# A change to a kernel

A Trainium2 kernel in raw Bass. Each change is traced through the code before it is run; then its result is given, and at the end why.

## The inputs

From the reference program:

~~~python
kernel_name = 'mk_decoder_postln_d1_seqx_r8_4365b9'
~~~

The reference program's inputs, by name, type and shape:

~~~text
x: float32 [8, 128, 128]
ctx_1024: float32 [8, 77, 128]
L0_attn_w_qkv: float32 [128, 3072]
L0_attn_w_conv: float32 [16, 1, 13, 1]
L0_attn_w_fc: float32 [1024, 128]
L0_attn_b_fc: float32 [128]
L0_ffn_gate_w: float32 [128, 8]
L0_ffn_w1: float32 [8, 128, 512]
L0_ffn_b1: float32 [8, 512]
L0_ffn_w2: float32 [8, 512, 128]
L0_ffn_b2: float32 [8, 128]
~~~

## The kernel

This version passes the check below. Parts that the changes do not touch are left out, as marked.

~~~python
from contextlib import ExitStack
import concourse.bass as bass
from concourse import mybir
F32 = mybir.dt.float32
U32 = mybir.dt.uint32
ALU = mybir.AluOpType
ACT = mybir.ActivationFunctionType
AX_X = mybir.AxisListType.X
P = 128
B, N, D = 8, 128, 128
H, DH = 16, 64
M = 32
L = N // M
ITERS = 6
K = 13
S = 77
E, F = 8, 512
FK = F // P
PAIRS = H // 2
HG = H // 4
# ... lines 21 to 23 left out
NB = B * N // P + E - 1
EPS = 1e-5
# ... lines 26 to 32 left out
ROW = D + 2
NS = 4
LOADS = ((NS, 6), (6, NB))
# ... lines 36 to 42 stand in the diff
def cubic_factors():
    r = 4.0
    for _ in range(60):
# ... lines 46 to 48 left out
def program(nc, x, ctx_in, w_qkv, w_conv, w_fc, b_fc, gate_w, w1, b1, w2, b2, out):
    ctx = ExitStack()
    with ctx:
        def sb(name, shape, dtype=F32):
            return ctx.enter_context(nc.sbuf_tensor(name, shape, dtype))
        def sem(name):
            return ctx.enter_context(nc.semaphore(name))
        banks = ctx.enter_context(nc.psum_tensor("banks", [P, 8, BANK], F32))
        bank = [banks[:, i, :] for i in range(8)]
# ... lines 58 to 60 left out
        x_sb = sb("x_sb", [P, B, D])
# ... lines 62 to 80 left out
        ctxe = sb("ctxe", [S, B, DE])
        res = sb("res", [P, 2 * DE])
        ctxT = sb("ctxT", [P, B, S])
        xb = sb("xb", [P, B, D])
        gw = sb("gw", [P, E])
        b1T = sb("b1T", [P, E * FK])
        st = sb("st", [P, 1440])
        prio = sb("prio", [P, E])
# ... lines 89 to 95 stand in the diff
        expert_u = sb("expert_u", [1, NB], U32)
        number_u = sb("number_u", [P, NB], U32)
        xl = E3T[:, 1, 0:B * M]
        b1n = YT[0:E * FK, 0, 0:P]
        bfc = YT[:, 1, 0:D]
# ... lines 101 to 108 left out
        gx = v_flat[0:S, 0:1024].rearrange("p (b n) -> p b n", b=B)
        w2s = E3[:].rearrange("p b g n -> p (b g n)").rearrange("p (e k d) -> p e k d", e=E, k=FK)
        y = wqkv[:, 0:1024].rearrange("p (b d) -> p b d", b=B)
# ... lines 112 to 118 stand in the diff
        chosen = [A1[:].rearrange("p b h m -> p (b h m)")[:, BANK * n:BANK * n + NS * P] for n in range(2, 8)]
        chosen += [YT[:, n, 0:NS * P] for n in range(2)]
        qk_flat = qkl[:].rearrange("p a w c -> p (a w c)")
        xs = WT[:].rearrange("p w a d -> p (w a d)")[:, 0:NB * ROW].rearrange("p (j c) -> p j c", j=NB)
        xsT = qk_flat[:, 0:NB * P].rearrange("p (j t) -> p j t", j=NB)
        ys = qk_flat[:, NB * P:2 * NB * P].rearrange("p (j d) -> p j d", j=NB)
        w1b = gg_flat[:, 0:W1_SLOTS * F].rearrange("p (s f) -> p s f", s=W1_SLOTS)
        hT = gg_flat[:, 2048:2048 + 3 * F].rearrange("p (s c) -> p s c", s=3)
        yt = gg_flat[:, 4096:4096 + 4 * D].rearrange("p (s d) -> p s d", s=4)
        b2b = gg_flat[:, 5120:5120 + B2_SLOTS * D].rearrange("p (s d) -> p s d", s=B2_SLOTS)
# ... lines 129 to 135 left out
        ve, ac = sem("vector_step"), sem("scalar_step")
# ... lines 137 to 158 left out
        attn_mm, var_ready, std_ready, x1_ready = sem("attn_mm"), sem("var_ready"), sem("std_ready"), sem("x1_ready")
        x1T_mm, x1T_ready, cs_mm, gx_ready, xa_mm = (sem("x1T_mm"), sem("x1T_ready"), sem("cs_mm"), sem("gx_ready"),
                                                     sem("xa_mm"))
        x2_ready, res_ready, gsum_ready, gwc_ready = sem("x2_ready"), sem("res_ready"), sem("gsum_ready"), sem("gwc_ready")
        ctxg_mm, ctxe_ready, nmr_ready = sem("ctxg_mm"), sem("ctxe_ready"), sem("nmr_ready")
        gate_scaled, gate_exp, weight_ready = sem("gate_scaled"), sem("gate_exp"), sem("weight_ready")
        counting_ready, slot_no_ready, chosen_ready, sorted_mm = (sem("counting_ready"), sem("slot_no_ready"),
# ... lines 166 to 173 stand in the diff
        xsT_mm, xsT_ready = sem("xsT_mm"), sem("xsT_ready")
        up_mm, h_ready, down_mm, ys_ready = sem("up_mm"), sem("h_ready"), sem("down_mm"), sem("ys_ready")
        down_read, slot_var, slot_rstd, rows_sent = (sem("down_read"), sem("slot_var"), sem("slot_rstd"),
# ... lines 177 to 181 left out
        xs_dram = nc.dram_tensor("sorted_tokens", (NB * P, ROW), F32)
        toeplitz = bass.AP(padded, 0, [[1, P], [2 * P - 1, H], [1, N]])
        cols = {}
        at = 0
        for name, n in (("mx2", GROUPS), ("rs2", GROUPS), ("cs", GROUPS), ("rows", GROUPS), ("peak", 2), ("pk", 2),
# ... lines 187 to 194 stand in the diff
            cols[name] = (at, n)
            at += n
        assert at <= 1440
        def stat(name, lo=0, n=None):
            a, k = cols[name]
            return st[:, a + lo:a + lo + (k if n is None else n)]
        steps = ITERS * CH
        def expert_numbers(engine, lo, hi):
            _, values = nc.values_load_multi_w_load_instructions(expert_u[0:1, lo:hi], engines=[engine], min_val=0,
                                                                 max_val=E - 1)
            return list(values)
        def xa(n):
            return banks[:, XA_BANK[n]:XA_BANK[n] + 2, 0:2 * DE].rearrange("p k (b c) -> p k b c", b=2)
        def xa_of(b):
            return xa(b // HB)[:, b % HB // 2, b % 2, :]
# ... lines 210 to 219 left out
        def _(sp):
# ... lines 221 to 227 left out
            sp.dma_start(bfc, b_fc.rearrange("(a d) -> a d", a=1).broadcast_to([P, D])).then_inc(in_bfc, 16)
# ... lines 229 to 259 left out
            for n, (lo, hi) in enumerate(LOADS):
                sp.dma_start(xs[:, lo:hi, :], slot_rows(xs_dram)[:, lo:hi, :]).then_inc(xs_loaded[n], 16)
            for j in range(EARLY, EARLY + 2):
                second_bias(j)
            for j in range(EARLY + 2, NB):
# ... lines 265 to 267 left out
            sp.wait_ge(rows_sent, 16 * NB)
        @block.gpsimd
        def _(pool):
            nc.gpsimd.memset(stat("mhalf"), -0.5).then_inc(minus_half, 1)
            nc.gpsimd.memset(stat("carry", HB * E, E), 0.0).then_inc(pads_zero, 1)
# ... lines 273 to 280 left out
            nc.gpsimd.memset(ones[:], 1.0).then_inc(const_ready, 1)
            for e in range(E):
                nc.gpsimd.memset(prio[:, e:e + 1], float(E - e)).then_inc(const_ready, 1)
# ... lines 284 to 294 stand in the diff
                nc.gpsimd.memset(below[:, e, 0:e], 1.0).then_inc(route_const, 1)
            pool.wait_ge(taps_zero, 1)
            pool.wait_ge(in_taps, 16)
# ... lines 298 to 300 left out
            nc.gpsimd.tensor_scalar(tapr[:, P - 1:P], tapr[:, P - 1:P], 1.0, None, ALU.add).then_inc(taps_ready, 1)
            pool.wait_ge(ident_ready, 1)
            for q in range(4):
                eye = ident[quad(q), quad(q)]
                nc.gpsimd.tensor_scalar(eye_a[quad(q), :], eye, QA, None, ALU.mult).then_inc(const_ready, 1)
# ... lines 306 to 311 stand in the diff
            nc.gpsimd.tensor_tensor(xb[:], x_sb[:], bfc.unsqueeze(1).broadcast_to([P, B, D]), ALU.add
                                    ).then_inc(xb_ready, 1)
            pool.wait_ge(c_ready, 1)
            for n in range(2):
                nc.gpsimd.tensor_scalar(V[:, 16 * n:16 * n + 16, 1, :], A2[:, 16 * n:16 * n + 16], stat("c"), None,
                                        ALU.mult).then_inc(W0_ready, 1)
            for b in range(B):
                pool.wait_ge(rsum3, b + 1)
                nc.gpsimd.tensor_tensor(E3[:, b], E3[:, b], stat("r3", HG * b, HG).unsqueeze(2)
                                        .broadcast_to([P, HG, N]), ALU.mult).then_inc(attn3_ready, 1)
                pool.wait_ge(rsum1, b + 1)
                nc.gpsimd.tensor_tensor(A1[:, b], A1[:, b], stat("rs1", H * b, H).unsqueeze(2)
                                        .broadcast_to([P, H, M]), ALU.mult).then_inc(A1_ready, 1)
# ... lines 325 to 327 left out
            for n in range(NS):
                nc.gpsimd.tensor_scalar(slot_no[:, P * n:P * n + P], counting[:], float(P * n), None, ALU.add
# ... lines 330 to 335 left out
            def deviation(n):
                lo = HB * (n % 2)
                pool.wait_ge(var_ready, n + 1)
                nc.gpsimd.tensor_tensor(stat("rstd", lo, HB), stat("sd", lo, HB), stat("mhalf").broadcast_to([P, HB]),
                                        ALU.pow).then_inc(std_ready, 1)
            def sort_rows(n, lo, hi):
                pool.wait_ge(x2_ready, hi)
# ... lines 343 to 358 left out
                nc.gpsimd.tensor_tensor(stat("rstd", j, 1), stat("sd", j, 1), stat("mhalf"), ALU.pow
                                        ).then_inc(slot_rstd, 1)
            slot_deviation(0)
            for j in range(NB):
                if j + 1 < NB:
                    slot_deviation(j + 1)
                pool.wait_ge(number_ready, B + 1 + sum(j >= lo for lo, _ in LOADS))
# ... lines 366 to 371 left out
        def _(pe):
            mm, tr = nc.tensor.matmul, nc.tensor.transpose
# ... lines 374 to 441 left out
            def scale():
                pe.wait_ge(const_ready, 1)
                pe.wait_ge(cinv_ready, 1)
                mm(bank[3][:, 256:257], ones[:], stat("cinv")[0:1, :], start=True, stop=True).then_inc(c_mm, 1)
            def head_values(n, first, second):
                for p in range(4 * n, 4 * n + 4):
                    for w in range(2):
                        k = slice(DH * w, DH * w + DH)
                        c = P * (p % 4)
                        i = mm(bank[second if w else first][:, c:c + P], WT[k, 2, p, :], wfc[k, p, :],
                               start=True, stop=True)
                i.then_inc(NV_mm, 1)
            def first_contexts():
                for b in range(4):
                    i = tr(bank[0][:, S * b:S * b + S], ctxn[:, b, :], ident[0:S, 0:S])
                i.then_inc(ctxT_mm, 1)
            def small_transposes():
# ... lines 459 to 465 stand in the diff
            def squares(n):
                for g in range(16 * n, 16 * n + 16):
                    for q in range(4):
                        t = A2T[quad(q), g, :]
                        i = mm(bank[3 + n][quad(q), M * (g % 16):M * (g % 16) + M], t, t, start=True, stop=True)
                i.then_inc(P0_mm, 1)
# ... lines 472 to 481 left out
            for s in range(B + 5):
# ... lines 483 to 519 left out
                if 4 <= s < B + 4:
# ... lines 521 to 524 left out
                    mm(bank[0][:], x_sb[:, b, :], E3T[:, b % 2, :], start=True, stop=True).then_inc(YT_mm, 1)
# ... lines 526 to 624 left out
            halves = (range(0, B // 2), range(B // 2, B))
# ... lines 626 to 630 left out
            for b in halves[0]:
                attention_output(b)
            for b in halves[1]:
# ... lines 634 to 636 left out
            def transposed(src, ready, n, done):
                for b in halves[n]:
# ... lines 639 to 641 left out
            def context_scores(n):
                pe.wait_ge(x1T_ready, n + 1)
                for b in halves[n]:
                    i = mm(bank[2 + n][0:S, N * (b % 4):N * (b % 4) + N], ctxT[:, b, :], xTn[:, N * b:N * b + N],
                           start=True, stop=True)
                i.then_inc(cs_mm, 1)
# ... lines 648 to 659 stand in the diff
            def context_values(n):
                pe.wait_ge(gx_ready, n + 1)
                pe.wait_ge(ctxe_ready, 1)
                for b in halves[n]:
                    i = mm(xa_of(b), gx[:, b, :], ctxe[:, b, :], start=False, stop=(b % 2 == 1))
                i.then_inc(xa_mm, 1)
            width = (1 + HB) * E
            def earlier_half():
                for b in range(HB):
                    mm(bank[1][:, 0:width], ones_pp[:],
                       stat("gm0", (HB + b) * E, E).unsqueeze(1).broadcast_to([P, 1 + HB, E]), start=(b == 0), stop=False)
                pe.wait_ge(carry_ready, 1)
                mm(bank[1][:, 0:width], ones[:], stat("carry")[0:1, :], start=False, stop=False)
            def ranks(n):
                pe.wait_ge(sel_ready, n + 1)
                mm(bank[n][:, 0:width], before[:], stat(f"gm{n}", HB * E, width), start=(n == 0), stop=False)
                for k in range(1, 1 + HB):
                    i = mm(bank[n][:, 0:width], ones_pp[:], stat(f"gm{n}", (HB - k) * E, width),
                           start=False, stop=(k == HB))
                i.then_inc(rank_mm, 1)
            def sorted_cleared():
                pe.wait_ge(xs_zero, 1)
                pe.wait_ge(number_ready, B)
                for n in range(2):
                    mm(bank[2 + n][:, 0:2 * ROW], ones[:], xs[0:1, 0:2, :], start=True, stop=False)
            def sorted_rows(n):
                pe.wait_ge(weight_ready, n + 1)
                for b in halves[n]:
                    pe.wait_ge(x2_ready, b + 1)
                    pe.wait_ge(chosen_ready, b + 1)
                    for j in range(NS):
                        i = mm(bank[2 + j // 2][:, ROW * (j % 2):ROW * (j % 2) + ROW], chosen[b][:, P * j:P * j + P],
# ... lines 692 to 694 left out
            def keep_busy(n):
                for _ in range(n):
                    mm(bank[2][:, 0:P], ones_pp[:], ident[:], start=True, stop=True)
# ... lines 698 to 701 left out
            context_gates()
            residual(0)
# ... lines 704 to 711 stand in the diff
            ranks(1)
            keep_busy(3)
            sorted_cleared()
            sorted_rows(0)
            sorted_rows(1)
            def tokens_transposed(j):
                if j < NS:
                    pe.wait_ge(rows_stored[j // 2], 1)
                else:
                    pe.wait_ge(xs_loaded[sum(j >= lo for lo, _ in LOADS[1:])], 16)
                    pe.wait_ge(xsT_ready, j - 1)
                tr(bank[T_BANKS[j] if j < NS else 6 + j % 2][:, 0:P], xs[:, j, 0:D], ident[:]).then_inc(xsT_mm, 1)
            def down(j):
# ... lines 725 to 727 left out
                for k in range(FK):
                    i = mm(bank[4 + j % 2][:, 0:D], hT[:, j % 3, P * k:P * k + P], w2s[:, experts[j], k, :],
# ... lines 730 to 756 left out
        def _(act):
            for i in range(2):
                act.wait_ge(xl_ready, i + 1)
                nc.scalar.copy(xT[:, BANK * i:BANK * (i + 1)], bank[i][:]).then_inc(xT_ready, 1)
# ... lines 761 to 766 left out
            for p in range(1, PAIRS, 2):
                act.wait_ge(qkl_mm, p + 1)
                nc.scalar.copy(qkl[:, p], bank[QKL_BANKS[p]][:].rearrange("p (w c) -> p w c", w=2)).then_inc(qkl_odd, 1)
# ... lines 770 to 780 left out
            def head_values(n, first, second):
                act.wait_ge(NV_mm, n + 1)
                nc.scalar.copy(NV[:, 8 * n:8 * n + 8:2, :], bank[first][:].rearrange("p (a d) -> p a d", a=4)
                               ).then_inc(ac, 1)
                nc.scalar.copy(NV[:, 8 * n + 1:8 * n + 8:2, :], bank[second][:].rearrange("p (a d) -> p a d", a=4)
                               ).then_inc(NV_ready, 1)
            def contexts(n):
                act.wait_ge(ctxT_mm, n + 1)
                nc.scalar.copy(ctxT[:, 4 * n:4 * n + 4, :],
                               bank[7 * n][:, 0:4 * S].rearrange("p (a s) -> p a s", a=4)).then_inc(ctxT_ready, 1)
            def small_transposes():
                contexts(1)
                nc.scalar.copy(counting[:], bank[7][:, BANK - P:BANK]).then_inc(counting_ready, 1)
                nc.scalar.mul(gwc, bank[7][:, BANK - P - E:BANK - P], -1.0 / D).then_inc(gsum_ready, 1)
                nc.scalar.copy(b1T[:], bank[7][:, 4 * S:4 * S + E * FK]).then_inc(b1T_ready, 1)
# ... lines 796 to 803 left out
            for s in range(B + 5):
                if 4 <= s < B + 4:
                    act.wait_ge(YT_mm, s - 3)
                    nc.scalar.copy(YT[:, (s - 4) % 2, :], bank[0][:]).then_inc(YT_ready, 1)
                if s < B:
# ... lines 809 to 811 left out
                    for g in range(HG):
                        nc.scalar.activation(E3[:, s, g, :], bank[5 + s % 2][:, N * g:N * g + N], ACT.Exp,
                                             bias=stat("nm3", HG * s + g, 1), scale=DH ** -0.5 / L,
                                             accum_out=stat("s3", HG * s + g, 1)).then_inc(exp3_done, 1)
# ... lines 816 to 822 left out
                if s >= 5:
                    b = s - 5
                    act.wait_ge(R_mm, b + 1)
                    nc.scalar.copy(R[:, b], bank[3 + b % 2][:].rearrange("p (g d) -> p g d", g=HG)).then_inc(R_ready, 1)
            for k in range(steps):
# ... lines 828 to 836 left out
                if last:
                    nc.scalar.mul(V[:, GC * c:GC * c + GC, 1, :], ps[:, :, 1, :], 0.25).then_inc(V_ready, 1)
                else:
                    nc.scalar.mul(V[:, GC * c:GC * c + GC], ps, 0.25).then_inc(V_ready, 1)
            for b in range(1, B, 2):
                act.wait_ge(CT_mm, b + 1)
                nc.scalar.copy(CT[:, b], bank[4 + b % 4][:].rearrange("p (g n) -> p g n", g=HG)).then_inc(CT_odd, 1)
            def values(b):
                act.wait_ge(U_mm, b + 1)
                nc.scalar.copy(U[:, b], bank[b % 4][:].rearrange("p (g d) -> p g d", g=HG)).then_inc(U_scalar, 1)
            def transposed(n, done, ready):
                act.wait_ge(done, n + 1)
                nc.scalar.copy(xTn[:, BANK * n:BANK * n + BANK], bank[n][:]).then_inc(ready, 1)
            def context_gelu(n):
                act.wait_ge(cs_mm, n + 1)
                nc.scalar.activation(gx[:, 4 * n:4 * n + 4, :], bank[2 + n][0:S, :].rearrange("p (b n) -> p b n", b=4),
# ... lines 853 to 858 left out
            def second_norm(n):
                for b in range(HB * n, HB * n + HB):
                    nc.scalar.activation(x2[:, b, :], xa_of(b)[:, 0:D], ACT.Identity, bias=stat("nmr", b, 1),
                                         scale=stat("rstd", b, 1)).then_inc(x2_ready, 1)
            def gate_weights(n):
                act.wait_ge(gate_scaled, n + 1)
                gs = stat("gs", HB * E * n, HB * E)
                nc.scalar.activation(gs, gs, ACT.Exp).then_inc(gate_exp, 1)
# ... lines 867 to 883 stand in the diff
            def tokens_transposed(j):
                act.wait_ge(xsT_mm, j + 1)
                nc.scalar.copy(xsT[:, j, :], bank[T_BANKS[j] if j < NS else 6 + j % 2][:, 0:P]).then_inc(xsT_ready, 1)
            act.wait_ge(xs_cleared, 16)
            act.wait_ge(sorted_mm, 1)
            nc.scalar.copy(xs[:, 0:2, :], bank[2][:, 0:2 * ROW].rearrange("p (j c) -> p j c", j=2)).then_inc(rows_stored[0], 1)
            for j in range(NS):
                tokens_transposed(j)
            for j in range(NB):
                if NS < j + 1 < NB:
# ... lines 894 to 897 left out
                for k in range(FK):
                    nc.scalar.activation(hT[:, j % 3, P * k:P * k + P], bank[j % 3][:, P * k:P * k + P], ACT.Gelu,
                                         bias=b1T3[:, experts[j], k:k + 1]).then_inc(h_ready, 1)
# ... lines 901 to 907 left out
        def _(dve):
            v = nc.vector
            count = [0]
            def step(ins):
                ins.then_inc(ve, 1)
                count[0] += 1
            def settle():
                dve.wait_ge(ve, count[0])
# ... lines 916 to 922 left out
            for i in range(2):
# ... lines 924 to 928 left out
                v.tensor_tensor(A2[:, g], ps, stat("mx2", 16 * i, 16).unsqueeze(2).broadcast_to([P, 16, M]),
                                ALU.subtract).then_inc(sim2_shift, 1)
            for i in range(2):
# ... lines 932 to 937 left out
                v.tensor_tensor(A2[:, g], A2[:, g], stat("rs2", 16 * i, 16).unsqueeze(2).broadcast_to([P, 16, M]),
                                ALU.mult).then_inc(A2_ready, 1)
# ... lines 940 to 955 left out
            v.tensor_reduce(stat("peak", 1, 1), stat("rows"), AX_X, ALU.max).then_inc(peak_ready, 1)
# ... lines 957 to 963 left out
            for s in range(B + 3):
                if s == 1:
                    dve.wait_ge(gsum_ready, 1)
                    dve.wait_ge(in_gate, 16)
                    v.tensor_tensor(gwc, gwc, gw[:], ALU.add).then_inc(gwc_ready, 1)
                if s < B:
# ... lines 970 to 973 left out
                    step(v.tensor_reduce(stat("nm3", HG * s, HG),
                                         bank[5 + s % 2][:].rearrange("p (g n) -> p g n", g=HG), AX_X, ALU.max))
                    settle()
                    v.tensor_tensor(A1[:, s], ps, stat("mx1", H * s, H).unsqueeze(2).broadcast_to([P, H, M]),
                                    ALU.subtract).then_inc(sim1_shift, 1)
                    v.tensor_scalar(stat("nm3", HG * s, HG), stat("nm3", HG * s, HG), -DH ** -0.5 / L, None,
                                    ALU.mult).then_inc(max3_ready, 1)
# ... lines 981 to 989 left out
                if 1 <= s < B + 1:
                    b = s - 1
                    dve.wait_ge(exp3_done, HG * (b + 1))
                    v.reciprocal(stat("r3", HG * b, HG), stat("s3", HG * b, HG)).then_inc(rsum3, 1)
                    dve.wait_ge(exp1_done, b + 1)
# ... lines 995 to 1001 stand in the diff
            dve.wait_ge(const_ready, 1 + E + 4)
            for k in range(steps):
# ... lines 1004 to 1010 left out
                step(v.scalar_tensor_tensor(out=GB[:, g], in0=V[:, g, 0, :], scalar=QB,
                                            in1=eye_a[:].unsqueeze(1).broadcast_to([P, GC, M]),
                                            op0=ALU.mult, op1=ALU.add))
                dve.wait_ge(PV_mm, k + 1)
                ps = bank[c % 2][:].rearrange("p (g w m) -> p g w m", g=GC, w=2)
                if last:
                    v.scalar_tensor_tensor(out=MM[:, g, 1, :], in0=V[:, g, 1, :], scalar=ROOT, in1=ps[:, :, 1, :],
                                           op0=ALU.mult, op1=ALU.subtract).then_inc(MQ_ready, 1)
                else:
                    v.scalar_tensor_tensor(out=MM[:, g].rearrange("p g w m -> p (g w m)"),
                                           in0=V[:, g].rearrange("p g w m -> p (g w m)"), scalar=ROOT,
                                           in1=bank[c % 2][:], op0=ALU.mult, op1=ALU.subtract).then_inc(MQ_ready, 1)
                settle()
                v.tensor_tensor(Q[:, g, :], GB[:, g], ps[:, :, 0, :], ALU.add).then_inc(MQ_ready, 1)
# ... lines 1025 to 1034 left out
            def variance(n, rows):
                lo = HB * (n % 2)
                for b in range(lo, lo + HB):
                    step(v.bn_stats(stat("bn", 6 * b, 6), rows(b)))
                settle()
                for b in range(lo, lo + HB):
                    step(v.bn_aggr(stat("mv", 2 * b, 2), stat("bn", 6 * b, 6)))
                settle()
                v.tensor_scalar(stat("sd", lo, HB), mean_var(lo)[:, :, 1], EPS, None, ALU.add).then_inc(var_ready, 1)
            def mean_var(lo):
                return stat("mv", 2 * lo, 2 * HB).rearrange("p (b w) -> p b w", w=2)
            def first_norm(n):
                lo = HB * n
                dve.wait_ge(attn_mm, n + 1)
                step(v.tensor_tensor(y[:, lo:lo + HB, :], xb[:, lo:lo + HB, :],
                                     bank[4 + n][:].rearrange("p (b d) -> p b d", b=HB), ALU.add))
                settle()
                variance(n, lambda b: y[:, b, :])
                dve.wait_ge(std_ready, n + 1)
                for b in range(lo, lo + HB):
                    v.tensor_scalar(x1[:, b, :], y[:, b, :], stat("mv", 2 * b, 1), stat("rstd", b, 1),
                                    ALU.subtract, ALU.mult).then_inc(x1_ready, 1)
            he = [P, HB, E]
            def half(name, n, k=1):
                return stat(name, HB * k * n, HB * k)
# ... lines 1060 to 1075 stand in the diff
                step(v.tensor_reduce(half("gsm", n), gm, AX_X, ALU.max))
# ... lines 1077 to 1105 stand in the diff
                settle()
                step(v.tensor_tensor(slots, slots, grid(stat(f"gm{n}", HB * E, HB * E)), ALU.mult))
                settle()
                step(v.tensor_reduce(half("slot", n), slots, AX_X, ALU.add))
                settle()
                v.tensor_copy(slot_u[:, HB * n:HB * n + HB], half("slot", n)).then_inc(slot_ready, 1)
            def first_slots():
                dve.wait_ge(rank_mm, 1)
# ... lines 1114 to 1126 stand in the diff
                step(v.tensor_tensor(stat("base"), stat("room"), stat("start"), ALU.subtract))
            def second_slots():
# ... lines 1129 to 1137 stand in the diff
                step(v.tensor_tensor(stat("start"), stat("move"), stat("base"), ALU.add))
# ... lines 1139 to 1146 stand in the diff
                settle()
                step(v.tensor_tensor(held, stat("cum", 0, E)[0:1, :].unsqueeze(1).broadcast_to([1, EARLY, E]),
                                     block_no[:, 0:EARLY].unsqueeze(2).broadcast_to([1, EARLY, E]), ALU.is_le))
                settle()
                step(v.tensor_reduce(stat("bexp", 0, EARLY)[0:1, :], held, AX_X, ALU.add))
                settle()
                v.tensor_scalar(expert_u[:, 0:EARLY], stat("bexp", 0, EARLY)[0:1, :], float(E - 1), None, ALU.min
                                ).then_inc(expert_ready, 1)
            def other_experts():
                n = NB - EARLY
# ... lines 1157 to 1163 stand in the diff
                step(v.tensor_tensor(held, stat("cum")[0:1, :].unsqueeze(1).broadcast_to([1, n, 2 * E]),
                                     block_no[:, EARLY:].unsqueeze(2).broadcast_to([1, n, 2 * E]), ALU.is_le))
                settle()
                step(v.tensor_reduce(bexp, held, AX_X, ALU.add))
                settle()
                step(v.scalar_tensor_tensor(out=bexp, in0=held[:, :, E - 1], scalar=-float(E), in1=bexp,
# ... lines 1170 to 1197 stand in the diff
                dve.wait_ge(b2_in[j % B2_SLOTS], 16 * (j // B2_SLOTS + 1))
                if j >= 4:
                    dve.wait_ge(ys_ready, j - 3)
                v.tensor_tensor(yt[:, j % 4, :], bank[4 + j % 2][:, 0:D], b2b[:, j % B2_SLOTS, :], ALU.add
                                ).then_inc(down_read, 1)
            def numbers_taken(lo, hi):
                v.tensor_scalar(number_u[:, lo:hi], xs[:, lo:hi, D + 1], NO_ROW, None, ALU.add).then_inc(number_ready, 1)
            def normed(j):
                dve.wait_ge(slot_rstd, j + 1)
                v.tensor_scalar(ys[:, j, :], yt[:, j % 4, :], stat("mv", 2 * j, 1), stat("rstd", j, 1),
                                ALU.subtract, ALU.mult).then_inc(ys_ready, 1)
# ... lines 1209 to 1214 left out
            for j in range(NB):
                with_bias(j)
                for n, (lo, hi) in enumerate(LOADS):
# ... lines 1218 to 1231 left out
                v.tensor_scalar(stat("sd", j, 1), stat("mv", 2 * j + 1, 1), EPS, None, ALU.add).then_inc(slot_var, 1)
# ... lines 1233 to 1249 left out
~~~

## The check

Each version is built for the chip and then run in the instruction-level simulator with its race detector on. The run must end, and the outputs must be finite and agree with the reference within bounds. A version can fail by a data race, a semaphore race, a deadlock, NaN or inf, wrong values, a read of memory that it has not written, or a refusal by the build. The simulator fills memory that was never written with NaN and refuses most reads of bytes that still belong to an earlier tile.

## Change 1, to the kernel above

~~~diff
--- before.py
+++ after.py
@@ -36,7 +36,8 @@
 NO_ROW = 2048.0
 W1_SLOTS, B2_SLOTS = 4, 8
 HB = B // 2
-DE = D + E
+DE = D + E + 1
+ROUND = 1.5 * 2.0 ** 30
 EARLY = 4
 T_BANKS = (6, 7, 4, 5)
 XA_BANK = (6, 4)
@@ -89,7 +90,6 @@
         before = sb("before", [P, P])
         ones_pp = sb("ones_pp", [P, P])
         counting = sb("counting", [P, P])
-        full_at = sb("full_at", [P, 8])
         below = sb("below", [P, E, E])
         block_no = sb("block_no", [1, NB])
         slot_u = sb("slot_u", [P, B], U32)
@@ -112,7 +112,8 @@
         x1 = wqkv[:, 1024:2048].rearrange("p (b d) -> p b d", b=B)
         xTn = wqkv[:, 2048:3072]
         ctxn = ctxe[:, :, 0:D]
-        gwc = res[:, D:DE]
+        gwc = res[:, D:D + E]
+        gwm = res[:, D:DE]
         x2e = MM[:].rearrange("p g w m -> p (g w m)")[:, 0:B * ROW].rearrange("p (b c) -> p b c", b=B)
         x2 = x2e[:, :, 0:D]
         slot_no = E3T[:].rearrange("p s c -> p (s c)")[:, 0:NS * P]
@@ -166,8 +167,8 @@
                                                                   sem("chosen_ready"), sem("sorted_mm"))
         in_gate, pos_ready, number_ready = sem("in_gate"), sem("pos_ready"), sem("number_ready")
         minus_half, pads_zero = sem("minus_half"), sem("pads_zero")
-        route_const, sel_ready, rank_mm = (sem("route_const"), sem("sel_ready"),
-                                                       sem("rank_mm"))
+        route_const, sel_ready, rank_mm, squares_ready, gates_read = (sem("route_const"), sem("sel_ready"),
+                                                       sem("rank_mm"), sem("squares_ready"), sem("gates_read"))
         slot_ready, expert_ready, carry_ready = sem("slot_ready"), sem("expert_ready"), sem("carry_ready")
         xs_zero, xs_cleared, xs_sent = sem("xs_zero"), sem("xs_cleared"), sem("xs_sent")
         xs_loaded = [sem(f"xs_loaded{n}") for n in range(len(LOADS))]
@@ -187,8 +188,8 @@
                         ("prod", 1), ("cinv", 1), ("c", 1), ("mx1", B * H), ("rs1", B * H), ("nm3", B * HG),
                         ("s3", B * HG), ("r3", B * HG), ("bn", 6 * NB), ("mv", 2 * NB), ("sd", NB), ("rstd", NB),
                         ("mhalf", 1), ("pos", 1),
-                        ("gmx", B), ("grs", B), ("gp", B * E), ("gs", B * E), ("nmr", B), ("gsm", B),
-                        ("gm0", (1 + 2 * HB) * E), ("gm1", (1 + 2 * HB) * E), ("cmp", E * 8), ("tri", E * E),
+                        ("gmx", B), ("nm", HB), ("grs", B), ("gp", B * E), ("gs", B * E), ("nmr", B), ("gsm", B),
+                        ("gm0", (1 + 2 * HB) * E), ("gm1", (1 + 2 * HB) * E), ("tri", E * E),
                         ("nb0", E), ("nb", E), ("start", E), ("base", E), ("cum", 2 * E), ("room", E), ("move", E),
                         ("carry", (1 + HB) * E), ("over", HB * E),
                         ("slots", HB * E), ("slot", B), ("bexp", NB)):
@@ -284,11 +285,9 @@
             nc.gpsimd.memset(before[:], 1.0).then_inc(route_const, 1)
             nc.gpsimd.memset(ones_pp[:], 1.0).then_inc(route_const, 1)
             nc.gpsimd.memset(below[:], 0.0).then_inc(route_const, 1)
-            for k in range(8):
-                nc.gpsimd.memset(full_at[:, k:k + 1], float(P * k)).then_inc(route_const, 1)
             for j in range(NB):
-                nc.gpsimd.memset(block_no[:, j:j + 1], float(j)).then_inc(route_const, 1)
-            pool.wait_ge(route_const, 3 + 8 + NB)
+                nc.gpsimd.memset(block_no[:, j:j + 1], float(P * j)).then_inc(route_const, 1)
+            pool.wait_ge(route_const, 3 + NB)
             nc.gpsimd.affine_select(out=before[:], in_=before[:], compare_op=ALU.is_gt, fill=0.0, base=0,
                                     pattern=[[1, P]], channel_multiplier=-1).then_inc(route_const, 1)
             for e in range(1, E):
@@ -306,6 +305,7 @@
             pool.wait_ge(const_ready, 1 + E + 4)
             nc.gpsimd.tensor_copy(res[:, 0:D], ident[:]).then_inc(res_ready, 1)
             nc.gpsimd.memset(res[:, DE:2 * DE], 0.0).then_inc(res_ready, 1)
+            nc.gpsimd.memset(res[:, DE - 1:DE], 1.0 / D).then_inc(res_ready, 1)
             pool.wait_ge(xT_ready, 2)
             nc.gpsimd.tensor_copy(xTr, xT[:].rearrange("p (b n) -> p b n", b=B)[:, :, ::-1]).then_inc(xTr_ready, 1)
             pool.wait_ge(in_bfc, 16)
@@ -459,7 +459,7 @@
                 for b in range(4, B):
                     tr(bank[7][:, S * (b % 4):S * (b % 4) + S], ctxn[:, b, :], ident[0:S, 0:S])
                 tr(bank[7][:, 4 * S:4 * S + E * FK], b1n, ident[0:E * FK, 0:E * FK])
-                pe.wait_ge(route_const, 3 + 8 + NB + E)
+                pe.wait_ge(route_const, 3 + NB + E)
                 pe.wait_ge(in_gate, 16)
                 mm(bank[7][:, BANK - P - E:BANK - P], ones_pp[:], gw[:], start=True, stop=True)
                 mm(bank[7][:, BANK - P:BANK], ones_pp[:], before[:], start=True, stop=True).then_inc(ctxT_mm, 1)
@@ -648,12 +648,12 @@
             def context_gates():
                 pe.wait_ge(ctxT_ready, 2)
                 pe.wait_ge(gwc_ready, 1)
+                pe.wait_ge(res_ready, 3)
                 for b in range(B):
-                    i = mm(bank[0][0:S, E * b:E * b + E], ctxT[:, b, :], gwc, start=True, stop=True)
+                    i = mm(bank[0][0:S, (E + 1) * b:(E + 1) * (b + 1)], ctxT[:, b, :], gwm, start=True, stop=True)
                 i.then_inc(ctxg_mm, 1)
-            def residual(n):
-                pe.wait_ge(res_ready, 2)
-                for b in halves[n]:
+            def residual(n, lo=0, hi=HB):
+                for b in halves[n][lo:hi]:
                     at, w = DE * (b % 2), DE * (2 - b % 2)
                     mm(bank[XA_BANK[n] + b % HB // 2][:, at:at + w], xTn[:, N * b:N * b + N], res[:, 0:w],
                        start=(b % 2 == 0), stop=False)
@@ -704,8 +704,9 @@
             transposed(x1, x1_ready, 1, x1T_mm)
             context_values(0)
             context_scores(1)
-            residual(1)
+            residual(1, 0, 2)
             ranks(0)
+            residual(1, 2, HB)
             context_values(1)
             earlier_half()
             keep_busy(5)
@@ -867,17 +868,26 @@
             transposed(0, x1T_mm, x1T_ready)
             context_gelu(0)
             act.wait_ge(ctxg_mm, 1)
-            nc.scalar.copy(ctxe[:, :, D:DE], bank[0][0:S, 0:B * E].rearrange("p (b e) -> p b e", b=B)
+            nc.scalar.copy(ctxe[:, :, D:DE], bank[0][0:S, 0:B * (E + 1)].rearrange("p (b e) -> p b e", b=B)
                            ).then_inc(ctxe_ready, 1)
             transposed(1, x1T_mm, x1T_ready)
             context_gelu(1)
             nc.scalar.preload_act_table(ACT.Exp)
+            def squares():
+                act.wait_ge(gates_read, 2)
+                nc.scalar.mul(stat("nm").rearrange("p (k b) -> p k b", k=2), xa(1)[:, :, :, DE - 1], -1.0).then_inc(ac, 1)
+                act.wait_ge(ac, 3)
+                for b in range(HB, B):
+                    i = nc.scalar.activation(x2[:, b, :], xa_of(b)[:, 0:D], ACT.Square, bias=stat("nm", b - HB, 1),
+                                             accum_out=stat("sd", b, 1))
+                    i.then_inc(squares_ready, 1)
             for n in range(2):
                 act.wait_ge(nmr_ready, n + 1)
                 act.wait_ge(std_ready, 3 + n)
                 gate_weights(n)
                 second_norm(n)
                 if n == 0:
+                    squares()
                     act.wait_ge(expert_ready, 1)
                     experts = expert_numbers(mybir.EngineType.Activation, 0, EARLY)
             nc.scalar.preload_act_table(ACT.Gelu)
@@ -995,7 +1005,7 @@
                     step(v.tensor_reduce(stat("rs1", H * b, H), A1[:, b], AX_X, ALU.add))
                     settle()
                     v.reciprocal(stat("rs1", H * b, H), stat("rs1", H * b, H)).then_inc(rsum1, 1)
-            dve.wait_ge(route_const, 3 + 8 + NB + 1)
+            dve.wait_ge(route_const, 3 + NB + 1)
             step(v.tensor_reduce(stat("pos"), before[:], AX_X, ALU.add))
             settle()
             v.tensor_scalar(stat("pos"), stat("pos"), -1.0, float(N - 1), ALU.mult, ALU.add).then_inc(pos_ready, 1)
@@ -1060,16 +1070,16 @@
             def grid(a):
                 return a.rearrange("p (b e) -> p b e", e=E)
             def select(n):
-                z = xa(n)[:, :, :, D:DE]
+                z = xa(n)[:, :, :, D:D + E]
                 pairs = [P, 2, 2, E]
                 dve.wait_ge(xa_mm, n + 1)
                 step(v.tensor_reduce(half("gmx", n).rearrange("p (k b) -> p k b", k=2), z, AX_X, ALU.max))
                 settle()
-                step(v.tensor_tensor(half("gp", n, E).rearrange("p (k b e) -> p k b e", k=2, b=2), z,
-                                     half("gmx", n).rearrange("p (k b) -> p k b", k=2).unsqueeze(3).broadcast_to(pairs),
-                                     ALU.subtract))
+                v.tensor_tensor(half("gp", n, E).rearrange("p (k b e) -> p k b e", k=2, b=2), z,
+                                half("gmx", n).rearrange("p (k b) -> p k b", k=2).unsqueeze(3).broadcast_to(pairs),
+                                ALU.subtract).then_inc(gates_read, 1)
                 gm = grid(stat(f"gm{n}", HB * E, HB * E))
-                settle()
+                dve.wait_ge(gates_read, n + 1)
                 step(v.scalar_tensor_tensor(out=gm, in0=grid(half("gp", n, E)), scalar=0.0,
                                             in1=prio[:].unsqueeze(1).broadcast_to(he), op0=ALU.is_ge, op1=ALU.mult))
                 settle()
@@ -1077,29 +1087,32 @@
                 settle()
                 v.tensor_tensor(gm, gm, half("gsm", n).unsqueeze(2).broadcast_to(he), ALU.is_equal
                                 ).then_inc(sel_ready, 1)
-            def second_variance(n):
-                variance(2 + n, lambda b: xa_of(b)[:, 0:D])
+            def second_variance():
+                variance(2, lambda b: xa_of(b)[:, 0:D])
+            def squares_scaled():
+                dve.wait_ge(squares_ready, HB)
+                v.tensor_scalar(half("sd", 1), half("sd", 1), 1.0 / D, EPS, ALU.mult, ALU.add).then_inc(var_ready, 1)
             def shift_and_scale(n):
                 dve.wait_ge(std_ready, 3 + n)
                 v.tensor_tensor(grid(half("gs", n, E)), grid(half("gp", n, E)),
                                 half("rstd", n).unsqueeze(2).broadcast_to(he), ALU.mult).then_inc(gate_scaled, 1)
-                v.scalar_tensor_tensor(out=half("nmr", n), in0=mean_var(HB * n)[:, :, 0], scalar=-1.0,
-                                       in1=half("rstd", n), op0=ALU.mult, op1=ALU.mult).then_inc(nmr_ready, 1)
+                if n == 0:
+                    v.scalar_tensor_tensor(out=half("nmr", 0), in0=mean_var(0)[:, :, 0], scalar=-1.0,
+                                           in1=half("rstd", 0), op0=ALU.mult, op1=ALU.mult).then_inc(nmr_ready, 1)
+                else:
+                    v.tensor_tensor(half("nmr", 1), stat("nm"), half("rstd", 1), ALU.mult).then_inc(nmr_ready, 1)
             def token_weights(n):
                 dve.wait_ge(gate_exp, n + 1)
                 step(v.tensor_reduce(half("grs", n), grid(half("gs", n, E)), AX_X, ALU.add))
                 settle()
                 v.reciprocal(x2e[:, HB * n:HB * n + HB, D], half("grs", n)).then_inc(weight_ready, 1)
             ee = [P, E, E]
-            cmp3 = grid(stat("cmp"))
             tri = grid(stat("tri"))
             def blocks_needed(n, out):
-                step(v.tensor_tensor(cmp3, bank[n][:, HB * E:HB * E + E].unsqueeze(2).broadcast_to(ee),
-                                     full_at[:].unsqueeze(1).broadcast_to(ee), ALU.is_gt))
-                settle()
-                step(v.tensor_reduce(stat(out), cmp3, AX_X, ALU.add))
-                settle()
-                step(v.tensor_tensor(tri, below[:], stat(out).unsqueeze(1).broadcast_to(ee), ALU.mult))
+                step(v.tensor_scalar(stat(out), bank[n][:, HB * E:HB * E + E], (P - 1) / 2, ROUND, ALU.add, ALU.add))
+                settle()
+                step(v.scalar_tensor_tensor(out=tri, in0=stat(out).unsqueeze(1).broadcast_to(ee), scalar=-ROUND,
+                                            in1=below[:], op0=ALU.add, op1=ALU.mult))
                 settle()
             def slots_of(n):
                 slots = grid(stat("slots"))
@@ -1114,13 +1127,14 @@
                 blocks_needed(0, "nb0")
                 step(v.tensor_reduce(stat("start"), tri, AX_X, ALU.add))
                 settle()
-                step(v.scalar_tensor_tensor(out=grid(stat("slots")), in0=stat("start").unsqueeze(1).broadcast_to(he),
-                                            scalar=float(P), in1=grid(bank[0][:, 0:HB * E]),
-                                            op0=ALU.mult, op1=ALU.add))
-                v.tensor_scalar(grid(stat("carry", 0, HB * E))[0:1], stat("start")[0:1, :].unsqueeze(1).broadcast_to([1, HB, E]),
-                                float(P), None, ALU.mult).then_inc(carry_ready, 1)
+                step(v.tensor_tensor(grid(stat("slots")), stat("start").unsqueeze(1).broadcast_to(he),
+                                     grid(bank[0][:, 0:HB * E]), ALU.add))
+                v.tensor_copy(grid(stat("carry", 0, HB * E))[0:1], stat("start")[0:1, :].unsqueeze(1).broadcast_to([1, HB, E])
+                              ).then_inc(carry_ready, 1)
+                shift_and_scale(0)
                 slots_of(0)
-                step(v.tensor_tensor(stat("cum", 0, E), stat("start"), stat("nb0"), ALU.add))
+                step(v.scalar_tensor_tensor(out=stat("cum", 0, E), in0=stat("nb0"), scalar=-ROUND, in1=stat("start"),
+                                            op0=ALU.add, op1=ALU.add))
                 settle()
                 step(v.tensor_scalar(stat("room"), stat("cum", 0, E), -1.0, stat("cum", E - 1, 1), ALU.mult, ALU.add))
                 settle()
@@ -1129,9 +1143,7 @@
                 dve.wait_ge(rank_mm, 2)
                 rank = grid(bank[1][:, 0:HB * E])
                 over = grid(stat("over"))
-                step(v.tensor_scalar(over, rank, 1.0 / P, None, ALU.mult))
-                settle()
-                step(v.tensor_tensor(over, over, stat("cum", 0, E).unsqueeze(1).broadcast_to(he), ALU.is_ge))
+                step(v.tensor_tensor(over, rank, stat("cum", 0, E).unsqueeze(1).broadcast_to(he), ALU.is_ge))
                 blocks_needed(1, "nb")
                 step(v.tensor_reduce(stat("move"), tri, AX_X, ALU.add))
                 settle()
@@ -1139,8 +1151,7 @@
                 settle()
                 step(v.tensor_tensor(over, over, stat("start").unsqueeze(1).broadcast_to(he), ALU.mult))
                 settle()
-                step(v.scalar_tensor_tensor(out=grid(stat("slots")), in0=over, scalar=float(P), in1=rank,
-                                            op0=ALU.mult, op1=ALU.add))
+                step(v.tensor_tensor(grid(stat("slots")), over, rank, ALU.add))
                 slots_of(1)
             def first_experts():
                 held = stat("mx1", 0, EARLY * E)[0:1, :].rearrange("p (j e) -> p j e", j=EARLY)
@@ -1157,7 +1168,8 @@
                 held = stat("mx1", 0, n * 2 * E)[0:1, :].rearrange("p (j e) -> p j e", j=n)
                 first, second = stat("cum", 0, E)[0:1, :], stat("cum", E, E)[0:1, :]
                 bexp = stat("bexp", EARLY, n)[0:1, :]
-                step(v.tensor_tensor(second, stat("move")[0:1, :], stat("nb")[0:1, :], ALU.add))
+                step(v.scalar_tensor_tensor(out=second, in0=stat("nb")[0:1, :], scalar=-ROUND, in1=stat("move")[0:1, :],
+                                            op0=ALU.add, op1=ALU.add))
                 settle()
                 step(v.tensor_tensor(second, second, stat("room")[0:1, :], ALU.add))
                 settle()
@@ -1170,28 +1182,28 @@
                                             op0=ALU.mult, op1=ALU.add))
                 settle()
                 v.tensor_scalar(expert_u[:, EARLY:], bexp, float(E - 1), None, ALU.min).then_inc(expert_ready, 1)
-            def choose(n):
-                for b in range(HB * n, HB * n + HB):
+            def choose(lo, hi):
+                for b in range(lo, hi):
                     v.tensor_scalar(chosen[b], slot_no, stat("slot", b, 1), None, ALU.is_equal).then_inc(chosen_ready, 1)
             dve.wait_ge(xb_ready, 1)
             first_norm(0)
             first_norm(1)
             dve.wait_ge(pads_zero, 5)
-            dve.wait_ge(route_const, 3 + 8 + NB + E)
+            dve.wait_ge(route_const, 3 + NB + E)
             dve.wait_ge(slot_no_ready, NS)
             select(0)
-            second_variance(0)
+            second_variance()
             first_slots()
-            shift_and_scale(0)
             select(1)
             token_weights(0)
-            second_variance(1)
             first_experts()
-            choose(0)
+            choose(0, 2)
+            squares_scaled()
+            choose(2, HB)
             shift_and_scale(1)
             second_slots()
             token_weights(1)
-            choose(1)
+            choose(HB, B)
             other_experts()
             def with_bias(j):
                 dve.wait_ge(down_mm, j + 1)
~~~

### Trace

1. Hunks in order.
- Constants: DE goes 136 to 137, ROUND = 1.5*2^30 is new. It touches ctxe, res and the xa views.
- full_at is removed.
- gwc is now res[:, D:D+E], and gwm = res[:, D:DE].
- New semaphores squares_ready and gates_read.
- stat: "nm" (4) in, "cmp" (64) out.
- Pool: full_at memsets go, block_no holds P*j, the route_const counts lose 8, and res column DE-1 gets 1/D.
- PE: context_gates uses nine columns per b in bank 0 and waits res_ready 3. residual loses its wait and is split around ranks(0).
- ACT: wider ctxe copy, new squares().
- DVE: select uses gates_read, second_variance(1) becomes squares_scaled, slot arithmetic is in rows rather than blocks, shift_and_scale(0) moves, choose is split.

2. Shapes. bank[0][0:S, 9b:9b+9] ends at column 72. The rearrange of 72 columns with b=8 gives [S, 8, 9], and ctxe[:, :, 128:137] is also 9 wide. residual with b even writes w = 274 columns, below 512; with b odd, at = 137 and w = 137. xa(n) splits 274 into 2 x 137. In select, z = D:D+E keeps the maximum off the new mean column. Widths agree.

3. Is every byte of gwm and res written before PE reads it? Columns 0:128 come from the tensor_copy, 137:274 from the zero memset, 136 from the memset of 1.0/D, three res_ready increments in all. Columns 128:136 come from ACT's mul and DVE's add, then gwc_ready. context_gates waits `res_ready, 3` and `gwc_ready, 1`, and it precedes residual(0) on the same queue. The wait dropped from residual is therefore covered. Column 136 of xa is the row mean of x1 plus gx times the context's row mean, which is the mean of the row in xa columns 0:D.

4. route_const: 3 memsets + 15 block_no = 18, then the affine_select and seven below memsets reach 26 = 3+NB+E. The DVE wait of 19, DVE's later 26 and PE's 26 can all be met. The printed waits were all changed.

5. PE order: residual(1,0,2) takes b = 4,5 in bank 4, ranks(0) writes bank 0, residual(1,2,4) takes b = 6,7 in bank 5. The skill page on PSUM says start clears bits over one bank only. b=4 and b=6 each start their own bank, and ranks(0) starts bank 0, so no partial sum is lost. Is bank 0 free for ranks(0)? ACT's copy of it gives ctxe_ready, which context_values(0) waited for. Banks 4 and 5 were read by first_norm, whose x1_ready increments the x1 transpose consumes.

6. Could ranks(0) ahead of the second residual piece block? It waits sel_ready 1 from select(0), which needs xa_mm 1 from context_values(0), already issued. No cycle.

7. ACT squares(). It waits gates_read 2, that is, both selects' subtractions done. select(1) needs xa_mm 2, which needs gx_ready 2 from context_gelu(1), earlier on ACT. DVE reaches select(1) after first_slots, which needs rank_mm 1 and std_ready 3 (Pool, from var_ready 3 of second_variance). token_weights(0) needs gate_exp 1, which ACT gives before squares(), because gate_scaled 1 and nmr_ready 1 now come inside first_slots. squares_scaled then waits squares_ready 4, after first_experts, so ACT's expert_ready wait is also met. Pool's call order is left out, but x2_ready 4 already depended on std_ready 3. No cycle shows.

8. ac: the printed increments are one per head_values(n), n = 0 and 1 (16 heads, 8 per call), so 2. The mul makes 3, and `act.wait_ge(ac, 3)` orders nm before its use as bias, which the engine's queue alone would not. Some ACT lines are left out; by the printed lines 3 is exact.

9. PSUM collision: ACT reads banks 4 and 5 in the mul and in Square. Can DVE still read them? Its last read is the subtraction that raises gates_read to 2; the old bn_stats read of xa(1) is gone. PE writes banks 4 and 5 again in tokens_transposed(2), after sorted_rows(1) waited x2_ready 8. No two engines meet there.

10. Square writes x2[:, b] for b = 4..7 as scratch. Sorters wait x2_ready b+1, which only second_norm gives. second_norm(1) overwrites after nmr_ready 2, which depends on squares_ready 4. Column D (weights) lies outside 0:D. accum_out goes to sd 4..7. Was Pool's deviation(1) done reading sd? DVE waited std_ready 2 in first_norm(1) before it could raise gates_read, so yes. The scale-and-EPS gives var_ready 4, the count deviation(3) needs.

11. nm layout: k = bank, b = position, so nm[0..3] is rows b = 4..7, matching `stat("nm", b - HB, 1)` and half("nmr", 1). nmr = -mean*rstd as before. mean_var(0) is still the n=0 bn result.

12. Rounding. The fp32 step in [2^30, 2^31) is 128. Count 0: 63.5 goes to 0. Count 1: 64.5 goes to 128. Count 128: 191.5 goes to 128. Count 129: 192.5 goes to 256. Count 1024: 1087.5 goes to 1024. No integer count gives a tie, and subtracting ROUND is exact. tri is then rows times below, and start is in rows.

13. Is every consumer in rows? carry copies start; bank 1's rank therefore carries rows; over compares rank with cum in rows; room, base, move, second cum are sums of rows; slots = over*start + rank without P. Both uses of nb and nb0 subtract ROUND. block_no = P*j meets cum in both held comparisons. No factor P remains.

14. DVE settles: blocks_needed ends with settle; over and the rounding step are independent and both settled before over is reused. shift_and_scale(0) sits between the slots step and slots_of, which begins with settle, and reads gp after the gates_read wait. choose(0,2), (2,4), (4,8) keep chosen_ready in order b = 0..7.

15. Operands: tensor_tensor(over, rank, cum) and the slots add take one PSUM input each; the ACT mul reads PSUM fp32. The scalar page lists square among the cheap functions present in every set, so the Exp set serves. stat shrinks by 60 columns; SBUF grows by 32 + 8 - 32 bytes per partition, too little to sum.

16. Weighing: no fault found. The riskiest new access is Square's bias nm and its read of banks 4 and 5, closed by `act.wait_ge(ac, 3)` and `act.wait_ge(gates_read, 2)`. What remains is the left-out ACT lines that might touch ac. The forecast is a pass.

Verdict before the run: it passes the check (chance of passing: 85 in 100).

### Result

The version passed the check. It also gave the right result on a Trainium2 chip.

## Why change 1 passed

A near version failed with a data race:

~~~text
PsumBankConflict: PSUM bank conflict (core 0): DVE READ(banks) and the earlier Activation READ(banks) both use PSUM bank 4, partitions 0-31, and nothing orders them: the earlier instruction is Activation instruction #140 and engine DVE is only synchronized with Activation instructions through #134.
Prior Instruction I-3262 : ACT Activation wait:S[xa_mm]>=2 out=[dt.float32@st_set+647:[[1440, 128], [1, 4]]] in=[dt.float32@banks_set+2184:[[4096, 128], [512, 2], [137, 2]], 0, -1, 0] func=ActivationFunctionType.Identity  update:S[scalar_step]++1
[cut]
~~~

From that version to this one:

~~~diff
--- before.py
+++ after.py
@@ -168,6 +168,6 @@
         in_gate, pos_ready, number_ready = sem("in_gate"), sem("pos_ready"), sem("number_ready")
         minus_half, pads_zero = sem("minus_half"), sem("pads_zero")
-        route_const, sel_ready, rank_mm, squares_ready = (sem("route_const"), sem("sel_ready"),
-                                                       sem("rank_mm"), sem("squares_ready"))
+        route_const, sel_ready, rank_mm, squares_ready, gates_read = (sem("route_const"), sem("sel_ready"),
+                                                       sem("rank_mm"), sem("squares_ready"), sem("gates_read"))
         slot_ready, expert_ready, carry_ready = sem("slot_ready"), sem("expert_ready"), sem("carry_ready")
         xs_zero, xs_cleared, xs_sent = sem("xs_zero"), sem("xs_cleared"), sem("xs_sent")
@@ -875,5 +875,5 @@
             nc.scalar.preload_act_table(ACT.Exp)
             def squares():
-                act.wait_ge(xa_mm, 2)
+                act.wait_ge(gates_read, 2)
                 nc.scalar.mul(stat("nm").rearrange("p (k b) -> p k b", k=2), xa(1)[:, :, :, DE - 1], -1.0).then_inc(ac, 1)
                 act.wait_ge(ac, 3)
@@ -1076,9 +1076,9 @@
                 step(v.tensor_reduce(half("gmx", n).rearrange("p (k b) -> p k b", k=2), z, AX_X, ALU.max))
                 settle()
-                step(v.tensor_tensor(half("gp", n, E).rearrange("p (k b e) -> p k b e", k=2, b=2), z,
-                                     half("gmx", n).rearrange("p (k b) -> p k b", k=2).unsqueeze(3).broadcast_to(pairs),
-                                     ALU.subtract))
+                v.tensor_tensor(half("gp", n, E).rearrange("p (k b e) -> p k b e", k=2, b=2), z,
+                                half("gmx", n).rearrange("p (k b) -> p k b", k=2).unsqueeze(3).broadcast_to(pairs),
+                                ALU.subtract).then_inc(gates_read, 1)
                 gm = grid(stat(f"gm{n}", HB * E, HB * E))
-                settle()
+                dve.wait_ge(gates_read, n + 1)
                 step(v.scalar_tensor_tensor(out=gm, in0=grid(half("gp", n, E)), scalar=0.0,
                                             in1=prio[:].unsqueeze(1).broadcast_to(he), op0=ALU.is_ge, op1=ALU.mult))
~~~

The change gives ACT new reads of `xa(1)`, banks 4 and 5, while DVE reads the same banks in `select(1)`: a `tensor_reduce`, then the subtraction.

In the near version `squares()` waited `xa_mm` 2, the same event that releases `select(1)`, so nothing ordered the two engines. The message names the ACT read: four outputs, input offset 2184 = 4 * 512 + 136. That is bank 4, column `DE - 1`, the `nc.scalar.mul(stat("nm")...)`. The DVE instruction is not named; it is likely one of `select(1)`'s two reads.

Here the subtraction carries `.then_inc(gates_read, 1)` and ACT has `act.wait_ge(gates_read, 2)`. DVE waits `gates_read, n + 1` in place of the settle, so it keeps its own order for `gp`. The subtraction is DVE's last printed read of `xa(1)`, since bn_stats over the second half is gone.

The deciding rule is in the message and the PSUM skill page: two engines may not use one bank and quadrant unordered, even when both only read. The page measured ScalarE-read with VectorE-read raising the error on the chip.

The trace in hindsight. The forecast was right. Step 9 decided it: it asked whether DVE could still read banks 4 and 5 and closed that with `gates_read`, the line the near version lacked. Step 15 is false in "lists square among the cheap functions present in every set": the skill page names relu, copy, identity and abs there, while square stands in the list of activation functions and in the 1 ULP row; a compiler pass places any load needed. Step 9 is imprecise in "PE writes banks 4 and 5 again in tokens_transposed(2)": by `T_BANKS` that call writes bank 4, and `tokens_transposed(3)` writes bank 5; both come after `sorted_rows(1)`, so its conclusion stands. Steps 7 and 8 rested on left-out Pool and ACT lines; the passing runs settle that no deadlock or semaphore race arises from them on the tested inputs. These numbers recount: 26 on `route_const`, 72 columns, 274 columns, rounding step 128.

To carry over. When a change moves work on a PSUM result to a second engine, check that its wait follows the other engine's last read of that bank, not merely the matmul that filled it; two reads also conflict.
